# A change to a kernel

A Trainium2 kernel in raw Bass. Each change is traced through the code before it is run; then its result is given, and at the end why.

## The inputs

The reference program's inputs, by name, type and shape:

~~~text
L0_attn_x: float16 [4, 512, 512]
L0_attn_Wq: float16 [512, 512]
L0_attn_Wk: float16 [512, 128]
L0_attn_Wv: float16 [512, 128]
L0_attn_Wo: float16 [512, 512]
L0_ffn_SU_ug: float32 [512]
L0_ffn_SU_dp: float32 [2048]
L0_ffn_Wscale_ug: float32 [4096]
L0_ffn_Wscale_dp: float32 [512]
L0_ffn_W_up: float32 [2048, 512]
L0_ffn_W_gate: float32 [2048, 512]
L0_ffn_W_down: float32 [512, 2048]
L1_attn_Wq: float32 [384, 512]
L1_attn_Wk: float32 [384, 512]
L1_attn_Wv: float32 [384, 512]
L1_attn_Wo: float32 [512, 384]
L1_attn_Wb: float32 [6, 512]
L1_attn_Wa: float32 [6, 512]
L1_attn_Wg: float32 [384, 512]
L1_attn_conv_q: float32 [384, 4]
L1_attn_conv_k: float32 [384, 4]
L1_attn_conv_v: float32 [384, 4]
L1_attn_o_norm_w: float32 [64]
L1_attn_A_log: float32 [6]
L1_attn_dt_bias: float32 [6]
L1_ffn_up_weight: float32 [2048, 512]
L1_ffn_down_weight: float32 [512, 2048]
L1_ffn_up_scale: float32 [2048]
L1_ffn_down_scale: float32 [512]
L1_ffn_output_scale: float32 [1]
~~~

## The kernel

This version passes the check below. Parts that the changes do not touch are left out, as marked.

~~~python
import concourse.bass as bass
from concourse import mybir
from contextlib import ExitStack
F32 = mybir.dt.float32
F16 = mybir.dt.float16
I32 = mybir.dt.int32
ALU = mybir.AluOpType
ACT = mybir.ActivationFunctionType
AX = mybir.AxisListType
P = 128
B, T, D = 4, 512, 512
KT = D // P
TT = T // P
NT = B * TT
NH, NKV = 32, 8
G = NH // NKV
DH = D // NH
VW = DH + 1
SC = G * TT
INTER = 2048
FT = INTER // P
UG = 2 * FT
NCH = UG // 4
ONE = 1
RAISE = 16.0
def layer0(nc, d, x1_dram):
    ctx = ExitStack()
    with ctx:
        def sb(name, shape, dt):
            return ctx.enter_context(nc.sbuf_tensor(name, shape, dt))
        def sem(name):
            return ctx.enter_context(nc.semaphore(name))
        bank = [ctx.enter_context(nc.psum_tensor(f"bank{i}", [P, 512], F32)) for i in range(8)]
        SA, SB, OB, GB = bank[0:2], bank[2:4], bank[4], bank[5:8]
        ident = sb("ident", [P, P], F16)
        onecol = sb("onecol", [P, 1], F32)
        epscol = sb("epscol", [P, 1], F32)
        had = sb("had", [P, P], F32)
        wq = sb("wq", [P, KT, NKV, P], F16)
        wk = sb("wk", [P, KT, NKV, P], F16)
        wv = sb("wv", [P, KT, NKV * DH], F16)
        wo = sb("wo", [P, KT, D], F16)
        ug_hi = sb("ug_hi", [P, KT, 2 * INTER], F16)
        ug_lo = sb("ug_lo", [P, KT, 2 * INTER], F16)
        dn = sb("dn", [P, FT, D], F32)
# ... lines 46 to 49 left out
        wsd = sb("wsd", [P, D], F32)
# ... lines 51 to 53 left out
        invp = sb("invp", [P, 1 + NCH], F32)
        sun = sb("sun", [P, KT], F32)
        suc = sb("suc", [P, 2, KT], F32)
# ... lines 57 to 63 stand in the diff
        rs = sb("rs", [P, NT], F32)
        h = sb("h", [P, FT, T], F32)
        hflat = h[:, :, :].rearrange("p a b -> p (a b)")
# ... lines 67 to 69 left out
        q16 = sb("q16", [P, T], F16)
        kA = sb("kA", [P, T], F16)
        qB = sb("qB", [P, T], F16)
        kB = sb("kB", [P, T], F16)
        mS = sb("mS", [P, TT, P], F16)
        probs = sb("probs", [P, 4, T], F16)
        vaug = sb("vaug", [P, TT, NKV, VW], F16)
        rl = sb("rl", [P, SC], F32)
        otok = sb("otok", [P, TT, D], F16)
        oT = sb("oT", [P, KT, T], F16)
        tg = sb("tg", [P, T], F32)
        gs = sb("gs", [P, T], F32)
# ... lines 82 to 88 stand in the diff
            "turns", "x_in0", "x_in1", "x_in2", "x_in3", "const_in", "w_in0", "w_in1", "dn_in", "proj_in", "scal_in",
            "stats", "mvr", "sd_ready", "rs_ready", "xn_ready", "xnT_ps", "xnT_ready",
            "amax_ready", "amax_all", "pow_a", "pow_b", "suc_ready", "bf1", "bf2", "ug_ps", "ug_hi_ready", "ug_lo_ready",
            "sc_ready", "dbf", "dn_ps", "dn_ready", "init",
            "q_ps", "k_ps", "q_ready", "k_ready", "sa_ps", "max_done", "mT_ps", "qka_ready",
            "sb_ps", "p_ready", "pv_done", "rl_ready", "o_done", "v_ps", "v_ready",
            "gate_ps", "tanh_ready", "gs_done", "up_ps", "h_ready",
            "oT_ps", "oT_ready", "down_ps", "fd_done", "th_ready", "g2_done", "wo_ps", "y_done", "x1_ready", "x1_out0", "x1_out1", "xres_in0", "xres_in1", "spare_in")}
        def settle(eng):
            eng.sem_inc(S["turns"], 1)
        OWN0 = {
            "pe": ["sa_ps", "sb_ps", "mT_ps"],
# ... lines 101 to 109 left out
        def _(sp):
# ... lines 111 to 114 left out
            sp.dma_start(ident[:, :], d["ident16"]).then_inc(S["const_in"], 16)
            sp.dma_start(had[:, :], d["had"]).then_inc(S["const_in"], 16)
            sp.dma_start(onecol[:, :], d["onecol"]).then_inc(S["const_in"], 16)
# ... lines 118 to 121 left out
            def load_down():
                sp.wait_ge(S["xnT_ps"], NT)
                sp.dma_start(dn[:, :, :], d["down"]).then_inc(S["dn_in"], 16)
# ... lines 125 to 131 left out
            sp.dma_start(wq[:, :, :, :], d["wq"]).then_inc(S["proj_in"], 16)
            sp.dma_start(wk[:, :, :, :], d["wk"]).then_inc(S["proj_in"], 16)
            sp.dma_start(wv[:, :, :], d["wv"]).then_inc(S["proj_in"], 16)
            sp.dma_start(wo[:, :, :], d["wo"]).then_inc(S["proj_in"], 16)
            sp.dma_start(x1_dram[B].rearrange("t p n -> (t p) n"), d["ug"][0].rearrange("p k n -> (p k) n")).then_inc(S["spare_in"], 16)
            with sp.Fori(0, B) as b:
                for tt in range(TT):
# ... lines 139 to 145 left out
                    sp.dma_start(x1_dram[b, tt - 1], x1[:, (tt - 1) % 2, :]).then_inc(S[f"x1_out{(tt - 1) % 2}"], 16)
                sp.wait_ge(S["x1_ready"], b * TT + TT + ONE)
                settle(sp)
                sp.dma_start(x1_dram[b, TT - 1], x1[:, 1, :]).then_inc(S["x1_out1"], 16)
# ... lines 150 to 152 left out
        @block.gpsimd
        def _(pool):
# ... lines 155 to 160 stand in the diff
                                          bass.bass_isa.ReduceOp.max).then_inc(S["amax_all"], 1)
        @block.vector
        def _(v):
# ... lines 164 to 200 left out
            for c in range(NCH):
# ... lines 202 to 223 left out
                v.tensor_scalar(usc[:, 4 * c:4 * c + 4], wsc[:, 4 * c:4 * c + 4], powr[:, c + 1:c + 2],
                                float(D) ** -0.5 / RAISE, ALU.mult, ALU.mult).then_inc(S["sc_ready"], 1)
# ... lines 226 to 250 left out
            v.sem_inc(S["max_done"], 2)
            def row_max(un, i):
                v.wait_ge(S["sa_ps"], un * SC + i + 1 + ONE)
                qt, j = divmod(i, G)
                v.tensor_reduce(mS[:, qt, 32 * j + DH:32 * j + DH + 1], SA[i % 2][:, :], AX.X,
                                ALU.max).then_inc(S["max_done"], 1)
            def k_copy(un):
                v.wait_ge(S["k_ready"], un + 1)
                v.wait_ge(S["sb_ps"], un * SC + ONE)
                v.tensor_copy(kB[:, :], kA[:, :]).then_inc(S["qka_ready"], 1)
            def q_aug(un):
                v.wait_ge(S["mT_ps"], un + 1 + ONE)
                v.tensor_tensor(qB[:, :], q16[:, :], GB[0][:, :].bitcast(F16)[:, 0:T],
                                ALU.subtract).then_inc(S["qka_ready"], 1)
# ... lines 265 to 269 left out
            def up_mul(u, g, t):
                v.wait_ge(S["gs_done"], u * 2 + t + 1 + ONE)
                v.wait_ge(S["up_ps"], u * 2 + t + 1)
                ft = g * 2 + t
                v.scalar_tensor_tensor(h[:, ft, :], GB[2 * t][:, :], hsc[:, ft:ft + 1] if isinstance(ft, int) else hsc[:, bass.ds(ft, 1)],
                                       gs[:, :], ALU.mult, ALU.mult).then_inc(S["h_ready"], 1)
            def normalise(u, g):
                v.wait_ge(S["pv_done"], u * SC + SC + 4)
                v.wait_ge(S["o_done"], u + ONE)
                ob = OB[:, 0:SC * VW].rearrange("p (t j c) -> p t j c", t=TT, j=G)
                v.reciprocal(rl[:, :].rearrange("p (t j c) -> p t j c", t=TT, c=1),
                             ob[:, :, :, DH:VW]).then_inc(S["rl_ready"], 1)
                v.wait_ge(S["rl_ready"], u + 1)
                v.tensor_tensor(otok[:, :, bass.ds(g * (G * DH), G * DH)].rearrange("p t (j c) -> p t j c", j=G),
# ... lines 284 to 299 stand in the diff
                        if i == 0:
                            v.wait_ge(S["mT_ps"], u + 1 + ONE)
                        row_max(u + 1, i)
# ... lines 303 to 306 left out
                    k_copy(u + 1)
                    q_aug(u + 1)
# ... lines 309 to 311 left out
                u = b * NKV + (NKV - 1)
                gate_mul(u, 0)
                up_mul(u, NKV - 1, 0)
# ... lines 315 to 321 stand in the diff
                    v.tensor_tensor(fd[:, tt % 2, :], GB[1 + tt % 2][:, :], wsd[:, :], ALU.mult).then_inc(S["fd_done"], 1)
# ... lines 323 to 340 stand in the diff
                for kt in range(KT):
                    n = b * KT + kt
                    a.wait_ge(S["xnT_ps"], n + 1)
                    a.activation(xnT[:, kt, b * T:(b + 1) * T], bank[4 + n % 4][:, :].bitcast(F16)[:, 0:T],
                                 ACT.Copy).then_inc(S["xnT_ready"], 1)
            for c in range(NCH):
                a.wait_ge(S["suc_ready"], c + 1)
                for kt in range(KT):
                    n = KT * c + kt
                    a.wait_ge(S["ug_ps"], n + 1)
                    a.activation(ug_hi[:, kt, c * 512:(c + 1) * 512], bank[n % 4][:, :], ACT.Copy,
                                 scale=suc[:, c % 2, kt:kt + 1]).then_inc(S["ug_hi_ready"], 1)
            a.wait_ge(S["sc_ready"], 1)
            for n in range(FT):
                q, r = divmod(n, 4)
                ft = 2 * q + r % 2 + (FT // 2) * (r // 2)
                a.wait_ge(S["dn_ps"], n + 1)
                a.activation(dn[:, ft, :], bank[4 + n % 4][:, :], ACT.Copy,
                             scale=sudn[:, ft:ft + 1]).then_inc(S["dn_ready"], 1)
# ... lines 360 to 372 stand in the diff
                a.activation(probs[:, i % 4, :], SB[i % 2][:, :], ACT.Exp,
                             scale=float(DH) ** -0.5).then_inc(S["p_ready"], 1)
            def tanh_gate(u, g, t):
                a.wait_ge(S["gate_ps"], u * 2 + t + 1)
                a.wait_ge(S["gs_done"], u * 2 + t + ONE)
# ... lines 378 to 391 stand in the diff
                            tanh_gate(u, g, 0)
                    tanh_gate(u, g, 1)
                u = b * NKV + (NKV - 1)
                for i in range(SC):
                    exps(u, i)
# ... lines 397 to 409 stand in the diff
            start(pe, "pe")
            pe.wait_ge(S["const_in"], 48)
            for b in range(B):
                pe.wait_ge(S["xn_ready"], (b + 1) * TT)
                for kt in range(KT):
# ... lines 415 to 417 left out
                    bk = bank[4 + n % 4][:, :].bitcast(F16)
                    for tt in range(TT):
                        mm = pe.transpose(bk[:, tt * P:(tt + 1) * P], xn[:, b * TT + tt, kt * P:(kt + 1) * P], ident[:, :])
# ... lines 421 to 429 left out
            for n in range(FT):
                q, r = divmod(n, 4)
                ft = 2 * q + r % 2 + (FT // 2) * (r // 2)
# ... lines 433 to 435 left out
                pe.matmul(bank[4 + n % 4][:, :], had[:, :], dn[:, ft, :], start=True, stop=True).then_inc(S["dn_ps"], 1)
            pe.wait_ge(S["proj_in"], 64)
            pe.wait_ge(S["dn_ready"], FT)
            pe.wait_ge(S["ug_lo_ready"], KT * NCH)
# ... lines 440 to 461 stand in the diff
                qt, j = divmod(i, G)
                pe.wait_ge(S["max_done"], un * SC + i + 1)
                pe.matmul(SA[i % 2][:, :], q16[32 * j:32 * j + 32, qt * P:(qt + 1) * P],
                          kA[32 * j:32 * j + 32, :], start=True, stop=True).then_inc(S["sa_ps"], 1)
            def maxima(un, first):
                pe.wait_ge(S["max_done"], un * SC + SC + 2)
                if first:
                    pe.wait_ge(S["q_ready"], un + 1)
                else:
                    pe.wait_ge(S["h_ready"], un * 2 - 1 + ONE)
                bk = GB[0][:, :].bitcast(F16)
                for qt in range(TT):
                    mm = pe.transpose(bk[:, qt * P:(qt + 1) * P], mS[:, qt, :], ident[:, :])
                mm.then_inc(S["mT_ps"], 1)
            def score_b(u, i):
                kt, j = divmod(i, G)
                pe.wait_ge(S["p_ready"], u * SC + i + 1)
                pe.matmul(SB[i % 2][:, :], kB[32 * j:32 * j + 32, kt * P:(kt + 1) * P],
                          qB[32 * j:32 * j + 32, :], start=True, stop=True).then_inc(S["sb_ps"], 1)
            def weigh(u, g, i):
                kt, j = divmod(i, G)
                pe.wait_ge(S["p_ready"], u * SC + i + 3)
# ... lines 484 to 489 left out
            def ffn_mm(u, b, g, n, last):
# ... lines 491 to 493 left out
                if r == 0:
                    if grp == 0:
                        pe.wait_ge(S["h_ready"], u * 2 + ONE)
                        pe.wait_ge(S["fd_done"], b * TT + ONE)
                    if grp == 1:
                        pe.wait_ge(S["qka_ready"], u * 2 + 2 + ONE)
                        if not last:
                            pe.wait_ge(S["q_ready"], u + 2)
                    if grp == 2:
                        pe.wait_ge(S["gs_done"], u * 2 + ONE)
                        if not last:
                            pe.wait_ge(S["k_ready"], u + 2)
# ... lines 506 to 508 left out
                w = (ug_hi, ug_lo)[part]
                col = (g * 2 + t) * P + (0 if up else INTER)
# ... lines 511 to 537 stand in the diff
                    for i in range(SC):
                        if i == 0:
                            pe.wait_ge(S["q_ready"], u + 2)
                            pe.wait_ge(S["k_ready"], u + 2)
                        score_a(u + 1, i)
# ... lines 543 to 548 left out
                    weigh(u, g, SC - 2)
# ... lines 550 to 557 left out
                for i in range(SC):
# ... lines 559 to 562 left out
                        weigh(u, g, i - 2)
                    ffn_mm(u, b, g, 8 + i, True)
                weigh(u, g, SC - 2)
# ... lines 566 to 571 stand in the diff
                        pe.wait_ge(S["gs_done"], u * 2 + 2 + ONE)
                        pe.wait_ge(S["h_ready"], u * 2 + 2 + ONE)
# ... lines 574 to 579 stand in the diff
                def turn(kt):
                    if kt == 0:
                        pe.wait_ge(S["o_done"], u + 1 + ONE)
                        pe.wait_ge(S["p_ready"], u * SC + SC + 2)
                    if kt >= 2:
                        pe.wait_ge(S["oT_ready"], b * KT + kt - 1 + ONE)
                    bk = SB[kt % 2][:, :].bitcast(F16)
                    for qt in range(TT):
                        mm = pe.transpose(bk[:, qt * P:(qt + 1) * P], otok[:, qt, kt * P:(kt + 1) * P], ident[:, :])
                    mm.then_inc(S["oT_ps"], 1)
# ... lines 590 to 614 stand in the diff
MT = KW // P
NM = 3 * MT
HH = 3
NW1 = 4 * KW + 2 * LH
# ... lines 619 to 629 left out
HT = 2048 // P
# ... lines 631 to 634 left out
    for tt in range(TT):
# ... lines 636 to 639 left out
    for tt in range(TT + 1):
# ... lines 641 to 659 left out
def layer1(nc, d, x1_dram, lt_dram, s_dram, t_dram, out_dram):
# ... lines 661 to 663 left out
    with ctx:
        def sb(name, shape, dt=F32):
            return ctx.enter_context(nc.sbuf_tensor(name, shape, dt))
# ... lines 667 to 673 left out
        ident, upto, after, ones = (cmat[:, i, :] for i in range(4))
# ... lines 675 to 679 left out
        w1 = sb("w1", [P, 2, KT, NW1], F16)
        w1h, w1l = w1[:, 0], w1[:, 1]
        up = sb("up", [P, KT, 2048], F16)
        down = sb("down", [P, HT, D], F16)
        wo1 = sb("wo1", [P, MT, D])
        cw = sb("cw", [P, NM, CONV])
        usn = sb("usn", [P, HT])
        dsc = sb("dsc", [P, D])
        onw = sb("onw", [P, KW])
# ... lines 689 to 695 stand in the diff
        ipw = sb("ipw", [P, 2])
        un = sb("un", [P, 1])
        unh = sb("unh", [P, 1])
        hid = sb("hid", [P, 2, HT, T], F16)
        xT = sb("xT", [P, KT, 2, T], F16)
# ... lines 701 to 704 left out
        pre = sb("pre", [P, 2, CONV - 1 + T])
        ca = sb("ca", [P, T])
# ... lines 707 to 709 left out
        yT = sb("yT", [P, MT, T])
# ... lines 711 to 718 left out
        big = sb("big", [P, 14, LH, P])
        LT = [big[:, i] for i in range(4)]
# ... lines 721 to 728 stand in the diff
        res = sb("res", [P, 2, D])
        fd, th, sqf, ba = ca, ct, yT[:, 0, :], yT[0:2 * LH, 1, :]
# ... lines 731 to 733 left out
        silf = sil[:, :, :].rearrange("p a b -> p (a b)").bitcast(F16)
        xh = silf[:, 0:TT * D].rearrange("p (t n) -> p t n", t=TT)
        xl = silf[:, TT * D:2 * TT * D].rearrange("p (t n) -> p t n", t=TT)
        bigf = big[:, :, :, :].rearrange("p a b c -> p (a b c)")
        xb = bigf[:, 0:TT * D].rearrange("p (t n) -> p t n", t=TT)
        xs = bigf[:, TT * D:2 * TT * D].rearrange("p (t n) -> p t n", t=TT)
# ... lines 740 to 755 left out
        S = {n: sem("l1_" + n) for n in sum(OWN.values(), []) + [
            "const", "w_in0", "w_in1", "wo_in", "up_in", "dn_in", "turns", "m_h", "m_r", "m_a", "m_p", "un_r", "w1h_r", "w1l_r", "up_r", "down_r",
            "pads", "usn_r", "dsc_r", "negA_r", "onw_r"]}
        def settle(eng):
            eng.sem_inc(S["turns"], 1)
        def start(eng, who):
            for n in OWN[who]:
                eng.sem_inc(S[n], ONE + (3 if n in ("v_took", "a_took") else 0))
# ... lines 764 to 925 left out
        def _(v):
# ... lines 927 to 980 left out
            with v.Fori(0, B) as b:
                def take(*key):
                    v.wait_ge(S["v_full"], b * NV + VI[key] + 1 + ONE)
                    return vbank[VI[key] % 3]
# ... lines 985 to 1028 left out
                v.tensor_scalar(ssq[:, :, 0:LH], bk[:, :, 0:LH], 4e-6, float(HD), ALU.add, ALU.mult).then_inc(S["v_took"], 1)
                v.wait_ge(S["v_took"], b * NV + VI["ss",] + 1 + 3 + ONE)
# ... lines 1031 to 1035 left out
                def matrices(tt):
                    for nm, dst in (("KK", LT[tt]), ("KQ", BT[tt])):
                        for hf in range(2):
                            v.wait_ge(S["GTm_r"], (b * TT + tt) * 2 + hf + 1 + ONE)
                            v.tensor_tensor(dst[:, hf:LH:2, :], mats(take(nm, tt, hf)), GT[:, hf:LH:2, :],
                                            ALU.mult).then_inc(S["v_took"], 1)
# ... lines 1042 to 1078 left out
                small(5)
                for tt in range(TT + 1):
# ... lines 1081 to 1086 stand in the diff
                            bk = take("X", tt, lv, hf)
                            for j in range(HH):
# ... lines 1089 to 1091 left out
                            i.then_inc(S["v_took"], 1)
                    def add_to(dst, src, *key):
                        for hf in range(2):
                            v.tensor_tensor(dst[:, hf:LH:2, :], mats(take(*key, hf)), src[:, hf:LH:2, :],
                                            ALU.add).then_inc(S["v_took"], 1)
# ... lines 1097 to 1100 left out
                    if rec:
                        v.tensor_tensor(heads(Kt), heads(take("k", rt)[:, 0:KW]), hb(vec[:, rt, LH:2 * LH], HD), ALU.mult).then_inc(S["v_took"], 1)
                        v.tensor_tensor(heads(Rv), heads(take("v", rt)[:, 0:KW]), hb(rvs[:, rt, :], HD), ALU.mult).then_inc(S["v_took"], 1)
                        def every(t, hf):
                            return heads(t)[:, hf:LH:2, :]
                        for hf in range(2):
                            bk = take("S", rt, hf)[:, 0:KW].rearrange("p (i h c) -> p i h c", i=2, h=HH)
                            v.tensor_tensor(every(t1, hf), bk[:, 0], hb(nbg[:, rt, hf:LH:2], HD), ALU.mult).then_inc(S["kS_r"], 1)
                            v.tensor_tensor(every(o1, hf), bk[:, 1], hb(vec[:, rt, hf:LH:2], HD), ALU.mult).then_inc(S["v_took"], 1)
                        v.wait_ge(S["kS_r"], (w + 1) * 2 + ONE)
                        v.tensor_tensor(V2, t1, Rv, ALU.add).then_inc(S["V2_r"], 1)
                    if inv:
                        add_to(T_, T_, "Y", tt, 4)
                    if rec:
# ... lines 1115 to 1119 left out
                        v.scalar_tensor_tensor(gt, gt, 1.0, take("gate", rt)[:, 0:KW], ALU.add, ALU.mult).then_inc(S["v_took"], 1)
# ... lines 1121 to 1123 left out
                    if rec:
                        v.tensor_tensor(o1, take("O", rt)[:, 0:KW], o1, ALU.add).then_inc(S["v_took"], 1)
                    if inv:
                        corner_of(6)
                    if rec:
                        v.wait_ge(S["ssS_r"], w + 1 + ONE)
                        v.tensor_tensor(S_[:, nxt, :, :], take("SU", rt)[:, 0:MT * HD].rearrange("p (h c) -> p h c", h=MT), ssS[:, :, :],
                                        ALU.add).then_inc(S["v_took"], 1)
                        v.wait_ge(S["osq"], w + 1 + ONE)
                        v.tensor_reduce(os_[:, 0, :], heads(t1), AX.X, ALU.add).then_inc(S["oss_r"], 1)
# ... lines 1134 to 1137 left out
                    if rec:
                        v.wait_ge(S["orn_r"], w + 1 + ONE)
                        v.tensor_tensor(heads(o1), heads(o1), hb(os_[:, 2, :], HD), ALU.mult).then_inc(S["or_r"], 1)
                        v.wait_ge(S["or_r"], w + 1 + ONE)
                        v.wait_ge(S["gw_r"], w + 1 + ONE)
                        v.tensor_tensor(o1, o1, gt, ALU.mult).then_inc(S["y_r"], 1)
                layernorm(b + 1)
                for tt in range(TT):
# ... lines 1146 to 1148 left out
                    v.tensor_tensor(fd[:, :], fbank[tt % 2][:, :], dsc[:, :], ALU.mult).then_inc(S["fd_r"], 1)
                    v.wait_ge(S["th_r"], w + 1 + ONE)
                    v.scalar_tensor_tensor(th[:, :], th[:, :], 1.0, fd[:, :], ALU.add, ALU.mult).then_inc(S["g2_r"], 1)
                    v.wait_ge(S["g2_r"], w + 1 + ONE)
                    v.scalar_tensor_tensor(fd[:, :], take("wo", tt)[:, :], 0.5, th[:, :], ALU.mult, ALU.mult).then_inc(S["v_took"], 1)
                    v.wait_ge(S["v_took"], b * NV + VI["wo", tt] + 1 + 3 + ONE)
# ... lines 1155 to 1161 stand in the diff
            def turn_x(n, kts):
                for kt in kts:
                    a.wait_ge(S["a_full"], n * NA + kt + 1 + ONE)
                    a.activation(xT[:, kt, :, :].rearrange("p a b -> p (a b)"), abank[kt % 3][:, :].bitcast(F16), ACT.Copy).then_inc(S["a_took"], 1)
# ... lines 1166 to 1169 left out
            for kt in range(KT):
                a.activation(w1h[:, kt], wst[:, kt], ACT.Copy, scale=ipw[:, 0:1]).then_inc(S["w1h_r"], 1)
# ... lines 1172 to 1174 left out
            a.activation(down[:, :, :], dnst, ACT.Sign).then_inc(S["down_r"], 1)
# ... lines 1176 to 1178 left out
            with a.Fori(0, B) as b:
                def take(*key):
                    a.wait_ge(S["a_full"], b * NA + AI[key] + 1 + ONE)
                    return abank[AI[key] % 3]
# ... lines 1183 to 1189 left out
                a.activation(ba, take("ba")[0:2 * LH, :], ACT.Copy, scale=un[0:2 * LH, :]).then_inc(S["a_took"], 1)
                def evict_pre(m):
                    n = b * NM + m
                    a.wait_ge(S["conv"], (n - 1) * CONV + ONE if m >= 2 else b * NM * CONV + ONE)
                    a.activation(pre[:, m % 2, CONV - 1:], take("pre", m)[:, :], ACT.Copy, scale=un[:, :]).then_inc(S["a_took"], 1)
# ... lines 1195 to 1201 left out
                def three_mats(dst, fn, *key):
                    a.activation(dst[:, key[-1]:LH:2, :], take(*key)[:, 0:HH * P].rearrange("p (h c) -> p h c", h=HH), fn).then_inc(S["a_took"], 1)
                def decays(tt):
                    for hf in range(2):
                        if tt:
                            a.wait_ge(S["v_took"], b * NV + VI["KQ", tt - 1, hf] + 1 + 3 + ONE)
                        three_mats(GT, ACT.Exp, "DT", tt, hf)
                for m in range(5):
                    tanh_conv(m)
                    evict_pre(m + 2)
                    if m == 1:
                        a.wait_ge(S["v_took"], b * NV + VI["bat",] + 1 + 3 + ONE)
# ... lines 1214 to 1217 left out
                        a.activation(lz, ez, ACT.Ln, bias=onec[:, :]).then_inc(S["lz_r"], 1)
                tanh_conv(5)
                a.activation(vec[:, :, :].rearrange("p a b -> p (a b)"), take("vec")[:, 0:TT * 3 * LH], ACT.Exp).then_inc(S["a_took"], 1)
# ... lines 1221 to 1226 left out
                a.activation(sT[:, :], take("sT")[0:TT * LH, 0:P], ACT.Copy).then_inc(S["a_took"], 1)
# ... lines 1228 to 1235 left out
                def evict_y(rt):
                    a.activation(yT[:, :, rt * P:(rt + 1) * P], take("yT", rt)[:, 0:KW].rearrange("p (m c) -> p m c", m=MT), ACT.Copy).then_inc(S["a_took"], 1)
                for tt in range(TT + 1):
# ... lines 1239 to 1244 left out
                    if rec:
# ... lines 1246 to 1249 left out
                        a.activation(gt, vbank[VI["gate", rt] % 3][:, 0:KW], ACT.Tanh, scale=unh[:, :]).then_inc(S["gate_t"], 1)
# ... lines 1251 to 1253 left out
                    if inv:
                        three_mats(TTm[tt % 2], ACT.Copy, "TT", tt, 4, 0)
                        three_mats(TTm[tt % 2], ACT.Copy, "TT", tt, 4, 1)
                    if rec:
                        a.activation(U, take("U", rt)[:, 0:KW], ACT.Copy).then_inc(S["a_took"], 1)
# ... lines 1259 to 1261 left out
                    if inv:
                        three_mats(TTm[tt % 2], ACT.Copy, "TT", tt, 5, 0)
# ... lines 1264 to 1270 stand in the diff
                    a.wait_ge(S["fd_r"], w + 1 + ONE)
                    a.wait_ge(S["v_took"], b * NV + VI["wo", tt - 1] + 1 + 3 + ONE if tt else b * NV + 3 + ONE)
                    a.activation(th[:, :], fd[:, :], ACT.Tanh, scale=0.5).then_inc(S["th_r"], 1)
                    turn_x(b + 1, TURNS[tt])
        @block.tensor
        def _(pe):
# ... lines 1277 to 1290 left out
            with pe.Fori(0, B) as b:
                def vfill(*key):
                    pe.wait_ge(S["v_took"], b * NV + VI[key] + 1 + ONE)
# ... lines 1294 to 1319 left out
                three(bk[0:2 * LH, :], lambda i, kt: w1[:, i, kt, 4 * KW:NW1], x_half).then_inc(S["a_full"], 1)
# ... lines 1321 to 1367 left out
                for tt in range(TT):
# ... lines 1369 to 1383 left out
                    if tt == 1:
                        bk = afill("sT")
                        pe.wait_ge(S["small_r"], b * 5 + 3 + ONE)
                        pe.transpose(bk[0:TT * LH, 0:P], sn.rearrange("p t h -> p (t h)"), ident).then_inc(S["a_full"], 1)
# ... lines 1388 to 1393 left out
                ht = UP_HEAD + UP_MID
                def turn_y(rt):
# ... lines 1396 to 1402 stand in the diff
                    T_, TT_ = Tm[tt % 2], TTm[tt % 2]
                    rt = tt - 1
                    w = b * TT + rt
                    ups = UP_STEP[tt]
                    def product_X(lv):
                        for hf in range(2):
                            if lv == LEVELS[0]:
                                pe.wait_ge(S["T0_r"], (b * TT + tt) * 4 + hf + 1 + ONE)
                            else:
                                pe.wait_ge(S["v_took"], b * NV + VI["Y", tt, lv - 1, hf] + 1 + 3 + ONE)
                            mats(vfill, ("X", tt, lv, hf), lambda hh: LT[tt][:, hh, :], lambda hh: T_[:, hh, :])
                    def product_Y(lv):
                        for hf in range(2):
# ... lines 1416 to 1419 left out
                            pe.wait_ge(S["v_took"], b * NV + VI["X", tt, lv, hf] + 1 + 3 + ONE)
                            mats(vfill, ("Y", tt, lv, hf), lambda hh: TT_[:, hh, :], lambda hh: E[:, hh, :])
                    def turn_T(lv):
                        for hf in range(2):
                            pe.wait_ge(S["v_took"], b * NV + VI["Y", tt, lv, hf] + 1 + 3 + ONE)
# ... lines 1425 to 1427 left out
                    if rec:
                        for nm, base in (("k", MT), ("v", 2 * MT)):
                            bk = vfill(nm, rt)
                            for m in range(MT):
# ... lines 1432 to 1439 stand in the diff
                        for hf in range(2):
                            bk = vfill("S", rt, hf)
                            for i, base in enumerate((MT, 0)):
                                for j in range(HH):
                                    mm = pe.matmul(bk[:, (i * HH + j) * HD:(i * HH + j + 1) * HD], head(base, hf + 2 * j, rt),
                                                   S_[64 * hf:64 * hf + 64, rt % 2, j, :], start=True, stop=True)
# ... lines 1446 to 1451 stand in the diff
                        three(bk[:, 0:KW], lambda i, kt: xT[:, kt, i, rk], lambda j, kt: w1[:, j, kt, 3 * KW:4 * KW]).then_inc(S["v_full"], 1)
                    if ups:
# ... lines 1454 to 1459 left out
                    if rec:
                        bk = afill("U", rt)
# ... lines 1462 to 1470 left out
                    if rec:
                        bk = vfill("O", rt)
                        pe.wait_ge(S["a_took"], b * NA + AI["U", rt] + 1 + 3 + ONE)
# ... lines 1474 to 1486 left out
                    if inv:
                        for hf in range(2):
                            pe.wait_ge(S["a_took"], b * NA + AI["TT", tt, 5, hf] + 1 + 3 + ONE)
                            pe.wait_ge(S["v_took"], b * NV + VI["X", tt, 6, hf] + 1 + 3 + ONE)
# ... lines 1491 to 1511 left out
                for i in range(NV - VI["wo", TT - 1] - 1):
                    pe.transpose(vfill("spare", i)[0:2, 0:P], hsel[:, :], ident).then_inc(S["v_full"], 1)
def host_layout(i):
# ... lines 1515 to 1523 left out
    wq = a["L0_attn_Wq"].reshape(D, NKV, G, DH)
    wk = a["L0_attn_Wk"].reshape(D, NKV, 1, DH)
# ... lines 1526 to 1568 left out
def kernel(**inputs):
# ... lines 1570 to 1577 left out
    x1 = nc.dram_tensor("x1_scratch", (B + 1, TT, P, D), F32, kind="Internal").ap()
# ... lines 1579 to 1585 left out
~~~

## The check

Each version is built for the chip and then run in the instruction-level simulator with its race detector on. The run must end, and the outputs must be finite and agree with the reference within bounds. A version can fail by a data race, a semaphore race, a deadlock, NaN or inf, wrong values, a read of memory that it has not written, or a refusal by the build. The simulator fills memory that was never written with NaN and refuses most reads of bytes that still belong to an earlier tile. The race detector takes semaphore waits and drains, with what follows from them, as order. Queue order serves between TensorE's matmuls and transposes, except in the row-tile case below; on another engine it does not order a compute instruction's write after an earlier compute instruction's read, whatever the distance. It also counts as data races, when nothing orders them, two engines on one PSUM bank and 32-partition quadrant, reads included; two matmuls from different row tiles of one tiling mode into one bank and quadrant; and two Pool instructions in which different Q7 cores both read or both write the same 16 partitions, the cores being counted from each operand's start partition. A wait on an engine's compute instruction covers its earlier compute instructions. Most reads of SBUF or PSUM bytes last written under another tensor's name are refused, padding included.

## Change 1, to the kernel above

~~~diff
--- before.py
+++ after.py
@@ -57,7 +57,7 @@
         usc = sb("usc", [P, UG], F32)
         gsc = sb("gsc", [P, FT], F32)
         hsc = sb("hsc", [P, FT], F32)
-        xnT = sb("xnT", [P, KT, B * T], F16)
+        xnT = sb("xnT", [P, KT, (B + 1) * T], F16)
         st = sb("st", [P, NT, 6], F32)
         mv = sb("mv", [P, NT, 2], F32)
         sd = sb("sd", [P, NT], F32)
@@ -82,7 +82,7 @@
         fd = sb("fd", [P, 2, D], F32)
         th = sb("th", [P, 2, D], F32)
         xres = sb("xres", [P, 2, D], F16)
-        x1 = sb("x1", [P, 2, D], F32)
+        x1 = th
         dflat = dn[:, :, :].rearrange("p a b -> p (a b)").bitcast(F16).rearrange("p (i t n) -> p i t n", i=2, t=NT)
         x16, xn = dflat[:, 0], dflat[:, 1]
         S = {n: sem(n) for n in (
@@ -155,6 +155,8 @@
             pool.memset(mS[:, :, :], 0.0).then_inc(S["init"], 1)
             pool.memset(vaug[:, :, :, :], 1.0).then_inc(S["init"], 1)
             pool.memset(epscol[:, :], 1e-5).then_inc(S["init"], 1)
+            for kt in range(KT):
+                pool.memset(xnT[:, kt, B * T:], 0.0).then_inc(S["init"], 1)
             for c in range(1 + NCH):
                 pool.wait_ge(S["amax_ready"], c + 1)
                 pool.partition_all_reduce(amaxa[:, c:c + 1], amax[:, c:c + 1], P,
@@ -284,16 +286,14 @@
                                 ob[:, :, :, 0:DH],
                                 rl[:, :].rearrange("p (t j c) -> p t j c", t=TT, c=1).to_broadcast([P, TT, G, DH]),
                                 ALU.mult).then_inc(S["o_done"], 1)
-            v.wait_ge(S["init"], 3)
+            v.wait_ge(S["init"], 3 + KT)
             v.wait_ge(S["dn_ready"], FT)
             v.wait_ge(S["sc_ready"], 2 * NCH + 3)
+            for i in range(SC):
+                row_max(0, i)
+            k_copy(0)
+            q_aug(0)
             with v.Fori(0, B) as b:
-                for i in range(SC):
-                    if i == 0:
-                        v.wait_ge(S["mT_ps"], b * NKV + ONE)
-                    row_max(b * NKV, i)
-                k_copy(b * NKV)
-                q_aug(b * NKV)
                 with v.Fori(0, NKV - 1) as g:
                     u = b * NKV + g
                     for i in range(SC):
@@ -315,7 +315,7 @@
                 gate_mul(u, 1)
                 up_mul(u, NKV - 1, 1)
                 normalise(u, NKV - 1)
-                for tt in range(TT):
+                def ffn_out(tt):
                     n = b * TT + tt
                     v.wait_ge(S["down_ps"], n + 1)
                     v.wait_ge(S["x1_ready"], (n - 1 if tt >= 2 else b * TT) + ONE)
@@ -323,18 +323,32 @@
                     v.wait_ge(S["th_ready"], n + 1)
                     v.scalar_tensor_tensor(th[:, tt % 2, :], th[:, tt % 2, :], 1.0, fd[:, tt % 2, :],
                                            ALU.add, ALU.mult).then_inc(S["g2_done"], 1)
+                def result(tt):
+                    n = b * TT + tt
                     v.wait_ge(S["g2_done"], n + 1)
                     v.wait_ge(S["wo_ps"], n + 1)
-                    v.scalar_tensor_tensor(fd[:, tt % 2, :], SA[tt % 2][:, :], 0.5, th[:, tt % 2, :],
+                    v.scalar_tensor_tensor(fd[:, tt % 2, :], SB[tt % 2][:, :], 0.5, th[:, tt % 2, :],
                                            ALU.mult, ALU.mult).then_inc(S["y_done"], 1)
                     v.wait_ge(S["y_done"], n + 1 + ONE)
                     v.wait_ge(S[f"x1_out{tt % 2}"], (b * 2 + tt // 2) * 16 + ONE)
                     v.wait_ge(S[f"xres_in{tt % 2}"], (b * 2 + tt // 2 + 1) * 16)
                     v.tensor_tensor(x1[:, tt % 2, :], fd[:, tt % 2, :], xres[:, tt % 2, :], ALU.add).then_inc(S["x1_ready"], 1)
+                un = (b + 1) * NKV
+                for tt in range(TT):
+                    for i in range(4 * tt, 4 * tt + 4):
+                        if i == 0:
+                            v.wait_ge(S["mT_ps"], un + ONE)
+                        row_max(un, i)
+                    ffn_out(tt)
+                    if tt:
+                        result(tt - 1)
+                result(TT - 1)
+                k_copy(un)
+                q_aug(un)
         @block.scalar
         def _(a):
             start(a, "act")
-            a.wait_ge(S["init"], 3)
+            a.wait_ge(S["init"], 3 + KT)
             a.wait_ge(S["mvr"], NT)
             a.activation(sd[:, :], mv[:, :, 1], ACT.Sqrt, bias=epscol[:, :]).then_inc(S["sd_ready"], 1)
             for b in range(B):
@@ -360,13 +374,18 @@
             a.sem_inc(S["p_ready"], 2)
             a.wait_ge(S["const_in"], 48)
             a.wait_ge(S["sc_ready"], 2 * NCH + 3)
-            def projections(un):
+            def projections(un, first):
                 a.wait_ge(S["q_ps"], un + 1)
                 a.wait_ge(S["sa_ps"], un * SC + ONE)
                 a.wait_ge(S["qka_ready"], un * 2 + ONE)
                 a.activation(q16[:, :], GB[0][:, :], ACT.Copy).then_inc(S["q_ready"], 1)
                 a.wait_ge(S["k_ps"], un + 1)
-                a.activation(kA[:, :], GB[1][:, :], ACT.Identity, bias=onecol[:, :]).then_inc(S["k_ready"], 1)
+                a.activation(kA[:, :], (SA[0] if first else GB[1])[:, :], ACT.Identity, bias=onecol[:, :]).then_inc(S["k_ready"], 1)
+            def batch_start(b):
+                a.wait_ge(S["v_ps"], b + 1)
+                a.activation(vaug[:, :, :, 0:DH],
+                             OB[:, :].rearrange("p (t g c) -> p t g c", t=TT, g=NKV), ACT.Copy).then_inc(S["v_ready"], 1)
+                projections(b * NKV, True)
             def exps(u, i):
                 a.wait_ge(S["sb_ps"], u * SC + i + 1 + ONE)
                 a.wait_ge(S["pv_done"], u * SC + i + 1)
@@ -378,14 +397,11 @@
                 ft = g * 2 + t
                 a.activation(tg[:, :], GB[2 - t][:, :], ACT.Tanh,
                              scale=gsc[:, ft:ft + 1] if isinstance(ft, int) else gsc[:, bass.ds(ft, 1)]).then_inc(S["tanh_ready"], 1)
+            batch_start(0)
             with a.Fori(0, B) as b:
-                a.wait_ge(S["v_ps"], b + 1)
-                a.activation(vaug[:, :, :, 0:DH],
-                             OB[:, :].rearrange("p (t g c) -> p t g c", t=TT, g=NKV), ACT.Copy).then_inc(S["v_ready"], 1)
-                projections(b * NKV)
                 with a.Fori(0, NKV - 1) as g:
                     u = b * NKV + g
-                    projections(u + 1)
+                    projections(u + 1, False)
                     for i in range(SC):
                         exps(u, i)
                         if i == 1:
@@ -397,13 +413,14 @@
                     if i == 1:
                         tanh_gate(u, NKV - 1, 0)
                 tanh_gate(u, NKV - 1, 1)
+                batch_start(b + 1)
                 for kt in range(KT):
                     a.wait_ge(S["oT_ps"], b * KT + kt + 1)
                     a.activation(oT[:, kt, :], SB[kt % 2][:, :].bitcast(F16)[:, 0:T], ACT.Copy).then_inc(S["oT_ready"], 1)
                 for tt in range(TT):
                     n = b * TT + tt
                     a.wait_ge(S["fd_done"], n + 1 + ONE)
-                    a.wait_ge(S["y_done"], ((n - 1) if tt >= 2 else b * TT) + ONE)
+                    a.wait_ge(S[f"x1_out{tt % 2}"], (b * 2 + tt // 2) * 16 + ONE)
                     a.activation(th[:, tt % 2, :], fd[:, tt % 2, :], ACT.Tanh, scale=0.5).then_inc(S["th_ready"], 1)
         @block.tensor
         def _(pe):
@@ -440,22 +457,23 @@
             pe.sem_inc(S["pv_done"], 4)
             def xnb(b, kt):
                 return xnT[:, kt, bass.ds(b * T, T)]
-            def projections(un, b, g):
-                first = isinstance(g, int)
+            def project_q(un, b, g):
                 pe.wait_ge(S["qka_ready"], un * 2 + ONE)
-                if first:
+                if isinstance(g, int):
                     pe.wait_ge(S["h_ready"], un * 2 + ONE)
                 for kt in range(KT):
-                    mm = pe.matmul(GB[0][:, :], wq[:, kt, g, :] if first else wq[:, kt, bass.ds(g, 1), :], xnb(b, kt),
+                    mm = pe.matmul(GB[0][:, :], wq[:, kt, g, :] if isinstance(g, int) else wq[:, kt, bass.ds(g, 1), :], xnb(b, kt),
                                    start=kt == 0, stop=kt == KT - 1)
                 mm.then_inc(S["q_ps"], 1)
+            def project_k(un, b, g):
+                first = isinstance(g, int)
                 if first:
-                    pe.wait_ge(S["fd_done"], b * TT + ONE)
+                    pe.wait_ge(S["max_done"], un * SC + 2)
                 else:
                     pe.wait_ge(S["gs_done"], (un - 1) * 2 + ONE)
                     pe.wait_ge(S["k_ready"], un)
                 for kt in range(KT):
-                    mm = pe.matmul(GB[1][:, :], wk[:, kt, g, :] if first else wk[:, kt, bass.ds(g, 1), :], xnb(b, kt),
+                    mm = pe.matmul((SA[0] if first else GB[1])[:, :], wk[:, kt, g, :] if first else wk[:, kt, bass.ds(g, 1), :], xnb(b, kt),
                                    start=kt == 0, stop=kt == KT - 1)
                 mm.then_inc(S["k_ps"], 1)
             def score_a(un, i):
@@ -511,27 +529,31 @@
                 mm = pe.matmul(bk[:, :], w[:, kt, bass.ds(col, P)], xnb(b, kt), start=r == 0, stop=r == 7)
                 if r == 7:
                     mm.then_inc(S["up_ps" if up else "gate_ps"], 1)
-            with pe.Fori(0, B) as b:
+            def batch_start(b):
                 pe.wait_ge(S["o_done"], b * NKV + ONE)
                 for tt in range(TT):
                     for kt in range(KT):
                         mm = pe.matmul(OB[:, tt * P:(tt + 1) * P], xnT[:, kt, bass.ds(b * T + tt * P, P)],
                                        wv[:, kt, :], start=kt == 0, stop=kt == KT - 1)
                 mm.then_inc(S["v_ps"], 1)
-                u0 = b * NKV
-                projections(u0, b, 0)
-                pe.wait_ge(S["q_ready"], u0 + 1)
-                pe.wait_ge(S["k_ready"], u0 + 1)
+                project_q(b * NKV, b, 0)
+                project_k(b * NKV, b, 0)
+            def await_first(un):
+                pe.wait_ge(S["q_ready"], un + 1)
+                pe.wait_ge(S["k_ready"], un + 1)
+            batch_start(0)
+            await_first(0)
+            for i in range(SC):
+                score_a(0, i)
+            maxima(0, True)
+            with pe.Fori(0, B) as b:
+                pe.wait_ge(S["v_ready"], b + 1)
                 pe.wait_ge(S["y_done"], b * TT + ONE)
-                for i in range(SC):
-                    score_a(u0, i)
-                maxima(u0, True)
-                pe.wait_ge(S["v_ready"], b + 1)
-                pe.wait_ge(S["oT_ready"], b * KT + ONE)
                 settle(pe)
                 with pe.Fori(0, NKV - 1) as g:
                     u = b * NKV + g
-                    projections(u + 1, b, g + 1)
+                    project_q(u + 1, b, g + 1)
+                    project_k(u + 1, b, g + 1)
                     for n in range(8):
                         ffn_mm(u, b, g, n, False)
                     pe.wait_ge(S["qka_ready"], u * 2 + 2 + ONE)
@@ -566,6 +588,7 @@
                 weigh(u, g, SC - 1)
                 for n in range(24, 32):
                     ffn_mm(u, b, g, n, True)
+                un = (b + 1) * NKV
                 def down(tt):
                     bk = GB[1 + tt % 2]
                     if tt == 0:
@@ -574,6 +597,10 @@
                     if tt >= 2:
                         pe.wait_ge(S["fd_done"], b * TT + tt - 1 + ONE)
                     for ft in range(FT):
+                        if ft % 4 == 3:
+                            if tt == 0 and ft == 3:
+                                await_first(un)
+                            score_a(un, 4 * tt + ft // 4)
                         mm = pe.matmul(bk[:, :], h[:, ft, tt * P:(tt + 1) * P], dn[:, ft, :],
                                        start=ft == 0, stop=ft == FT - 1)
                     mm.then_inc(S["down_ps"], 1)
@@ -590,25 +617,26 @@
                 def project(tt):
                     if tt == 0:
                         pe.wait_ge(S["oT_ready"], b * KT + KT + ONE)
-                        pe.wait_ge(S["max_done"], u * SC + SC + 2)
                     if tt >= 2:
                         pe.wait_ge(S["y_done"], b * TT + tt - 1 + ONE)
                     for kt in range(KT):
-                        mm = pe.matmul(SA[tt % 2][:, :], oT[:, kt, tt * P:(tt + 1) * P], wo[:, kt, :],
+                        mm = pe.matmul(SB[tt % 2][:, :], oT[:, kt, tt * P:(tt + 1) * P], wo[:, kt, :],
                                        start=kt == 0, stop=kt == KT - 1)
                     mm.then_inc(S["wo_ps"], 1)
+                batch_start(b + 1)
                 down(0)
                 turn(0)
                 turn(1)
-                down(1)
                 turn(2)
                 turn(3)
+                down(1)
                 project(0)
                 down(2)
                 project(1)
                 down(3)
                 project(2)
                 project(3)
+                maxima(un, True)
 HD = 64
 LH = 6
 KW = LH * HD
@@ -689,7 +717,6 @@
         ab = sb("ab", [P, 2 * LH])
         negA = sb("negA", [P, LH])
         osc = sb("osc", [P, 1])
-        spare = sb("spare", [2, 1])
         am = sb("am", [P, 3])
         ama = sb("ama", [P, 2])
         pw = sb("pw", [P, 2])
@@ -721,8 +748,9 @@
         BT = [big[:, 4 + i] for i in range(4)]
         E, RT, GT, gU = (big[:, i] for i in range(8, 12))
         Tm, TTm = [big[:, 12], GT], [big[:, 13], gU]
-        tok = sb("tok", [P, 7, KW])
-        Rv, Kt, V2, U, o1, t1, gt = (tok[:, i, :] for i in range(7))
+        tok = sb("tok", [P, 8, KW])
+        Rv, Kt, V2, U, t1, gt = (tok[:, i, :] for i in (0, 1, 2, 3, 5, 6))
+        outs = tok[:, 4, :], tok[:, 7, :]
         S_ = sb("S_", [P, 2, MT, HD])
         ssS = sb("ssS", [P, MT, HD])
         os_ = sb("os_", [P, 3, LH])
@@ -1081,6 +1109,7 @@
                     inv, rec = tt < TT, tt > 0
                     T_, TT_ = Tm[tt % 2], TTm[tt % 2]
                     rt = tt - 1
+                    o1 = outs[rt % 2]
                     w = b * TT + rt
                     def corner_of(lv):
                         for hf in range(2):
@@ -1155,7 +1184,7 @@
                     v.wait_ge(S[f"res_in{tt % 2}"], (b * 2 + tt // 2 + 1) * 16 + ONE)
                     v.tensor_tensor(res[:, tt % 2, :], fd[:, :], res[:, tt % 2, :], ALU.add).then_inc(S["out_r"], 1)
                 for i in range(NV - VI["wo", TT - 1] - 1):
-                    v.tensor_copy(spare[:, :], take("spare", i)[0:2, 0:1]).then_inc(S["v_took"], 1)
+                    v.tensor_copy(am[0:2, 0:1], take("spare", i)[0:2, 0:1]).then_inc(S["v_took"], 1)
         @block.scalar
         def _(a):
             start(a, "act")
@@ -1264,7 +1293,7 @@
                         three_mats(TTm[tt % 2], ACT.Copy, "TT", tt, 5, 1)
                     if rec:
                         a.wait_ge(S["v_took"], b * NV + VI["O", rt] + 1 + 3 + ONE)
-                        a.activation(t1, o1, ACT.Square).then_inc(S["osq"], 1)
+                        a.activation(t1, outs[rt % 2], ACT.Square).then_inc(S["osq"], 1)
                 evict_y(TT - 1)
                 for tt in range(TT):
                     w = b * TT + tt
@@ -1396,7 +1425,7 @@
                     bk = afill("yT", rt)
                     pe.wait_ge(S["y_r"], b * TT + rt + 1 + ONE)
                     for m in range(MT):
-                        mm = pe.transpose(bk[:, m * P:(m + 1) * P], o1[:, m * P:(m + 1) * P], ident)
+                        mm = pe.transpose(bk[:, m * P:(m + 1) * P], outs[rt % 2][:, m * P:(m + 1) * P], ident)
                     mm.then_inc(S["a_full"], 1)
                 for tt in range(TT + 1):
                     inv, rec = tt < TT, tt > 0
@@ -1432,8 +1461,6 @@
                                 mm = pe.transpose(bk[:, m * P:(m + 1) * P], sil[:, base + m, rt * P:(rt + 1) * P], ident)
                             mm.then_inc(S["v_full"], 1)
                         if rt:
-                            turn_y(rt - 1)
-                        if rt:
                             pe.wait_ge(S["v_took"], b * NV + VI["SU", rt - 1] + 1 + 3 + ONE)
                         else:
                             pe.wait_ge(S["S0_r"], b + 1 + ONE)
@@ -1446,6 +1473,8 @@
                             mm.then_inc(S["v_full"], 1)
                     if inv:
                         product_Y(4)
+                    if tt > 1:
+                        turn_y(tt - 2)
                     if rec:
                         rk = slice(rt * P, (rt + 1) * P)
                         bk = vfill("gate", rt)
~~~

### Trace

1. Hunks in order.
 - xnT gains T columns. x1 becomes another name for th.
 - Pool adds KT memsets of the xnT tail, incrementing init. V and ACT now wait init at 3+KT.
 - V: unit 0's row_max, k_copy and q_aug precede the loop. Inside, batch b+1's row_max is mixed with ffn_out/result. The wo product moves from SA to SB.
 - ACT: batch_start(b+1) comes before the oT copies. The first unit's k is read from SA[0]. The tanh waits on x1_out.
 - PE: project_q/project_k are split. batch_start(b+1) and score_a are placed around and inside down. project goes to SB. maxima(un, True) comes last.
 - Layer 1: spare is dropped for am[0:2, 0:1], tok grows to 8, o1 alternates between slots 4 and 7, and turn_y moves below product_Y(4).

2. Space. Layer 0 xnT adds 4*512*2 = 4096 B and x1 releases 2*512*4 = 4096 B, net zero. Layer 1 adds 384*4 = 1536 B less the spare. That total cannot be formed from the printed lines.

3. Tail of xnT. Batch 4 reads columns 2048..2559. The memsets write exactly those, and ACT's setup writes end at 2048. ACT's first wait is `init >= 7`, ahead of its xnT copies. Its sc_ready, dn_ready and ug work follows, and PE waits on dn_ready. So PE is behind the memsets. The values are zero: q = 0, k = onecol, both finite.

4. Does x1 = th lose data? result(tt) reads th into fd with y_done, waits `y_done n+1+ONE`, then writes th[tt%2]. SP stores it after x1_ready. The next writer is ACT's tanh two tiles later, waiting `x1_out{tt%2} >= (b*2+tt//2)*16+ONE`. At b=0, tt=2 that is 17, the store of tile 0. At b=1, tt=1 it is 33, both stores of parity 1. Store k+1 of a parity needs the tanh that follows store k, so no other increments meet that wait. The full 16 means the store has finished reading.

5. fd. ffn_out(2) waits x1_ready b*4+1+ONE, from result(0), which stands before it in V order. ffn_out(3) needs result(1), also before it. ffn_out(0) and ffn_out(1) need all earlier batches. tanh(2) needs x1_out0 from result(0), and ffn_out(2) needs tanh(2): no cycle.

6. PE against V at the batch end.
 - score_a(un, 4*tt+ft//4) at ft = 3, 7, 11, 15 gives i = 0..15 over four down calls.
 - score_a(i) waits max_done un*16+i+1. With the preset 2, that is row_max(i-2) done, so SA[i%2] is free and successive row tiles in one bank are separated.
 - score_a(10) needs row_max(8), behind result(0). That needs wo_ps from project(0), issued before down(2).
 - score_a(14) needs row_max(12), behind result(1) and project(1), issued before down(3).
 - score_a(6) needs row_max(4), behind ffn_out(0), which needs only down(0) and tanh(0). It closes.

7. SA[0] as k bank. project_k waits `max_done >= un*SC+2`: every earlier row_max has finished. ACT reads after k_ps, and await_first holds score_a(un,0) until k_ready. At un=0 the bank was last used for ug tiles, and PE waited ug_lo_ready KT*NCH. The body producing ug_lo is left out, but the low part needs the high part, whose ACT read comes first.

8. GB[0]. project_q(un) waits qka_ready un*2+ONE and h_ready un*2+ONE, so q_aug and both up_mul reads are over. maxima waits q_ready un+1 before overwriting. In the next batch project_q(un+1) waits for 2*un+2 of qka_ready, the q_aug at the tail of V's loop.

9. GB[1]. project_k dropped `fd_done`. The next non-first project_k writes GB[1], last read by ffn_out(2). PE's loop start waits `y_done >= b*TT+ONE`. result(3) follows all ffn_out on V, and a wait on an instruction covers earlier ones. Closed, GB[2] included.

10. SB. turn(0) waits p_ready for all exps. turn(2) waits oT_ready 1, turn(3) waits 2, and project(0) waits all four. project(2) and project(3) wait y_done 1 and 2. Next-batch score_b is behind the loop-start y_done wait. The removed oT_ready wait is implied by project(0)'s own.

11. OB and vaug. batch_start(b+1) waits o_done (b+1)*8+ONE, the last normalise. ACT overwrites vaug after v_ps, which comes after every weigh on PE. The next weigh follows the v_ready b+1 wait. The four start groups in OB run one after another, so clearing bits harms none.

12. q16, kA, kB, mS. ACT waits sa_ps un*16+ONE and qka_ready un*2+ONE. k_copy waits sb_ps un*16+ONE. row_max(un,0) waits mT_ps un+ONE. In the last trip un = 32: V's q_aug waits mT_ps 33+ONE, given by the final maxima. Every extra wait has a producer.

13. ACT order. batch_start(b+1) before the oT copies needs v_ps, q_ps and k_ps, and PE issues those before turn(0). Matches.

14. turn_y. Between its old and new place stand only "S" and Y(4) fills on vbank. No afill is crossed, so the AI order holds. Old: rt-1 for rt>=1. New: tt-2 for tt>1. Same calls. V writes outs[rt%2] at S(rt). The last PE reader, turn_y(rt-2), was issued a step earlier, and v_full for S(rt) covers it.

15. Did the old turn_y also guard t1 and gt? V's next t1 write follows V's own waits on `or_r w+1`, which cover the earlier reduce of t1. ACT's write of gt needs the gate fill, still after turn_y(rt-1) with its y_r wait. Both stay ordered. Rv and Kt fills lay before turn_y in either version.

16. Square reads outs[rt%2], the buffer V just finished under O. turn_y reads outs by its own rt. At tt = 0 the index -1 picks slot 7, unused.

17. am[0:2, 0:1] is fp32 SBUF and a legal V destination. Its setup readers are left out; the m_a and m_p chain suggests they ended before the loop.

18. Forecast: no fault follows from the printed lines. The riskiest access is tanh writing th while SP stores it under the x1 name, closed by the x1_out wait. The remaining doubts are unseen: layer 1 space and hidden uses of am. The version should pass.

Verdict before the run: it passes the check (chance of passing: 80 in 100).

### Result

The version passed the check.

## Why change 1 passed

A near version deadlocked:

~~~text
DeadlockException: Deadlock detected!
simulate(): machine quiescent with 25 timeline(s) still parked — deadlock:
  Core 0: DVE waits for ACT, ACT waits for PE, PE waits for DVE.
  The program has branches, so an instruction said to be still to come may never run.
  Core 0: DVE is stuck at I-810 (TensorScalarPtr, kernel.py:324): th_ready (Sem157) is 0 and must be >= 1. ACT I-1383 (Activation, kernel.py:424) would add 1, but comes 4 instructions after I-1370, where ACT is stuck; 3 more instructions would add to it.
  Core 0: ACT is stuck at I-1370 (Activation, kernel.py:419): oT_ps (Sem153) is 2 and must be >= 3. PE I-2619 (Matmult, kernel.py:615) adds 1 o
~~~

From that version to this one:

~~~diff
--- before.py
+++ after.py
@@ -628,7 +628,7 @@
                 turn(0)
                 turn(1)
-                down(1)
                 turn(2)
                 turn(3)
+                down(1)
                 project(0)
                 down(2)
~~~

The delicate place is the new three-engine chain at the batch end.
- PE: `score_a(un, 4 * tt + ft // 4)` sits inside `down(tt)`. `score_a(6)`, in `down(1)`, waits `max_done >= un*16 + 7`; with the preset of 2, that is `row_max(un, 4)`.
- V: `row_max(un, 4)` stands behind `ffn_out(0)`, which waits `th_ready >= 1`.
- ACT: the tanh that gives `th_ready` stands behind all four oT copies, and the copies for kt 2 and 3 wait `oT_ps` 3 and 4, from `turn(2)` and `turn(3)`.

So both turns must precede `down(1)`. The passing order `turn(2)`, `turn(3)`, `down(1)` does this. `project(0)` before `down(2)` does the like for `score_a(10)`, and `project(1)` before `down(3)` for `score_a(14)`.

The near version put `down(1)` ahead of `turn(2)`. Its message shows DVE with `th_ready` 0 needing 1, ACT at I-1370 with `oT_ps` 2 needing 3, and the supplier I-2619 on PE still to come. PE's own stuck wait is cut off; it is likely `max_done` for `score_a(6)`. The rule, each engine taking its waits in program order, comes from the code and the message.

On a chip. No chip run of this version is shown, and a pass in the simulator leaves that open.

The trace in hindsight. The forecast was right, and step 6 came close to the deciding point. Step 6 is false where it says `ffn_out(0)` "needs only down(0) and tanh(0)": that tanh follows four oT copies on ACT, so all four turns are needed, `turn(2)` and `turn(3)` included. As written, the step would equally have cleared the near version, which deadlocked. Step 13 compares ACT's order with PE only up to `turn(0)` and never closes this. The other counts checked hold, among them 17 and 33 for `x1_out`, and `row_max(8)` and `row_max(12)`. The result settles for this check the layer 1 space total and the use of `am`, both resting on left-out lines; step 7 also leaned on the unseen `ug_lo` body.

To carry over. When matmuls that wait on another engine are placed inside an existing block, follow each such wait through the whole program order of every engine in the chain, including unrelated copies queued ahead of the needed instruction, and check that PE issues all their producers first.
